# A change to a kernel

A Trainium2 kernel in raw Bass. Each change is traced through the code before it is run; then its result is given, and at the end why.

## The inputs

From the reference program:

~~~python
kernel_name = 'mk_adj_ffn_d4_adj_256_16a8cf'
~~~

The reference program's inputs, by name, type and shape:

~~~text
x: float32 [2708, 256]
adj: float32 [2708, 2708]
L0_gnn_W: float32 [256, 512]
L0_ffn_router_w: float32 [32, 256]
L0_ffn_router_b: float32 [32]
L0_ffn_W1: float32 [32, 256, 64]
L0_ffn_b1: float32 [32, 64]
L0_ffn_W2: float32 [32, 64, 256]
L0_ffn_b2: float32 [32, 256]
L1_gnn_W1: float32 [256, 256]
L1_gnn_b1: float32 [256]
L1_gnn_W2: float32 [256, 256]
L1_gnn_b2: float32 [256]
L1_gnn_W3: float32 [256, 256]
L1_gnn_b3: float32 [256]
L1_gnn_g1: float32 [256]
L1_gnn_be1: float32 [256]
L1_gnn_g2: float32 [256]
L1_gnn_be2: float32 [256]
L1_gnn_g3: float32 [256]
L1_gnn_be3: float32 [256]
L1_ffn_gate_w: float32 [256, 8]
L1_ffn_gate_b: float32 [8]
L1_ffn_W1: float32 [8, 256, 512]
L1_ffn_b1: float32 [8, 512]
L1_ffn_W2: float32 [8, 512, 256]
L1_ffn_b2: float32 [8, 256]
L2_gnn_W_proj: float32 [256, 256]
L2_gnn_b_proj: float32 [256]
L2_gnn_W_gcn: float32 [256, 256]
L2_gnn_b_gcn: float32 [256]
L2_ffn_Wg: float32 [256, 8]
L2_ffn_bg: float32 [8]
L2_ffn_bias: float32 [8]
L2_ffn_W1: float32 [8, 256, 512]
L2_ffn_b1: float32 [8, 512]
L2_ffn_W2: float32 [8, 512, 256]
L2_ffn_b2: float32 [8, 256]
L3_gnn_Wm: float32 [256, 256]
L3_gnn_al: float32 [64]
L3_gnn_ar: float32 [64]
L3_ffn_sW1: float32 [256, 256]
L3_ffn_sb1: float32 [256]
L3_ffn_sW2: float32 [256, 128]
L3_ffn_sb2: float32 [128]
L3_ffn_sW3: float32 [128, 256]
L3_ffn_sb3: float32 [256]
L3_ffn_eW1: float32 [4, 256, 128]
L3_ffn_eb1: float32 [4, 128]
L3_ffn_eW2: float32 [4, 128, 64]
L3_ffn_eb2: float32 [4, 64]
L3_ffn_eW3: float32 [4, 64, 256]
L3_ffn_eb3: float32 [4, 256]
L3_ffn_gW: float32 [256, 4]
L3_ffn_gb: float32 [4]
~~~

## The kernel

This version passes the check below. Parts that the changes do not touch are left out, as marked.

~~~python
from contextlib import ExitStack
import numpy as np
import concourse.bass as bass
from concourse import mybir
F32 = mybir.dt.float32
F16 = mybir.dt.float16
ALU = mybir.AluOpType
ACT = mybir.ActivationFunctionType
AX = mybir.AxisListType
N = 2708
D = 256
P = 128
KT = -(-N // P)
NP = KT * P
FT = D // P
CH = 6
CW = 452
NC = CH * CW
HALF = NC // 2
CPH = CH // 2
LAST = N - (KT - 1) * P
RING = 4
STEPS = 2 * KT
LN_EPS = 1e-5
# ... lines 25 to 36 stand in the diff
    _at += _n
NCOLS = _at
_ROWS = {}
_at = 0
for _name, _n in (("router_b", E0), ("L1_b1", D), ("L1_b2", D), ("L1_b3", D), ("gate_b", E1), ("bg", E1),
                  ("bias", E1), ("gb", E3), ("sb3", D)):
# ... lines 43 to 49 left out
ST = 512
def build(nc, io, stop=99):
    ctx = ExitStack()
    with ctx:
        def sb(name, shape, dt=F32):
            return ctx.enter_context(nc.sbuf_tensor(name, shape, dt))
# ... lines 56 to 59 left out
        xT = sb("xT", [P, FT, NP])
        R1 = sb("R1", [P, FT * NP])
        nT = R1[:, :].rearrange("p (f n) -> p f n", f=FT)
        XH = sb("XH", [P, FT, NP], F16)
        XL = sb("XL", [P, FT, NP], F16)
        R2 = sb("R2", [P, KT * D])
        HH = R2[:, 0:KT * P].bitcast(F16).rearrange("p (k d) -> p k d", k=KT)
        HL = R2[:, KT * P:KT * D].bitcast(F16).rearrange("p (k d) -> p k d", k=KT)
        BIG = sb("BIG", [P, 16768])
# ... lines 69 to 71 left out
        cnt = BIG[:, 2 * RING * HALF + NP:2 * RING * HALF + NP + NC]
        etmp = sb("etmp", [P, 2, CW])
# ... lines 74 to 81 stand in the diff
        rowl = sb("rowl", [1, NROWS], F16)
# ... lines 83 to 90 stand in the diff
        meanf = sb("meanf", [P, P])
        ones16 = sb("ones16", [1, 512], F16)
        rev = sb("rev", [P, E0])
# ... lines 94 to 96 left out
        sm = sb("sm", [P, 4, KT, 1])
        gv = sb("gv", [P, 5, KT * HEADS])
        gm = sb("gm", [P, 2, HEADS])
        ps = ctx.enter_context(nc.psum_tensor("ps", [P, 8, 512], F32))
        scratch = nc.dram_tensor("adj_split", (2, KT, P, 2, HALF), F16).ap()
        ln_d = R2[:, 0:4 * CW].rearrange("p (u f n) -> p u f n", u=2, f=FT)
        ln_sq = R2[:, 4 * CW:8 * CW].rearrange("p (u f n) -> p u f n", u=2, f=FT)
# ... lines 104 to 114 stand in the diff
        def dyn(start, size):
            return slice(start, start + size) if isinstance(start, int) else bass.DynSlice(start, size)
        sems, counts = {}, {}
        class Stage:
            def __init__(self, kind, **totals):
# ... lines 120 to 129 left out
            def at(self, n):
                return self.base[n]
            def end(self, n):
                return self[n], self.base[n] + self.totals[n]
        def after(eng, *stages):
            for st in stages:
                for s, v in st.done:
                    eng.wait_ge(s, v)
        def mm3(pe, out, ah, al, bh, bl, start=False, stop=False):
# ... lines 139 to 160 stand in the diff
            v.wait_ge(LC["v"], 9)
            v.tensor_tensor(rowl[:, :], rowsf[:, :], rowh[:, :], ALU.subtract).then_inc(LC["v"], 1)
            v.tensor_tensor(b2l[:, :, :].rearrange("p a b -> p (a b)"), b2f[:, :],
                            b2h[:, :, :].rearrange("p a b -> p (a b)"), ALU.subtract).then_inc(LC["v"], 1)
        WS = Stage("w", ld0=0, ld1=0, hi=0, lo=0)
        wblocks = [0]
        class Split:
            def __init__(self, src, hi, lo, n, before, width=ST):
# ... lines 169 to 172 left out
            def loop(self, eng, body):
                with eng.Fori(0, self.n // 2) as g:
                    for u in range(2):
                        body(2 * g + u, 2 * g + u + self.base, u, g + self.base // 2)
            def sp(self, sp):
                after(sp, *self.before)
                def body(b, m, u, turn):
                    sp.wait_ge(WS["lo"], m + 1)
                    sp.dma_start(stage[:, u, 0:self.width], self.src[:, dyn(b * self.width, self.width)]).then_inc(WS[f"ld{u}"], 16)
# ... lines 182 to 226 left out
                v.sem_inc(s["lo"], 2)
# ... lines 228 to 248 left out
                    v.tensor_tensor(XL[:, :, chunk(c)], y, XH[:, :, chunk(c)], ALU.subtract).then_inc(s["lo"], 1)
# ... lines 250 to 278 left out
            def __init__(self, name, w, before, row=None, scaled=False):
                self.st = Stage("tok", mm=KT, hi=KT, lo=KT + 2)
                self.w, self.before, self.row, self.scaled = w, before, row, scaled
                self.done = [self.st.end("lo")]
            def loop(self, eng, body):
                with eng.Fori(0, KT // 2) as g:
                    for u in range(2):
                        body(2 * g + u, u)
            def pe(self, pe):
                after(pe, *self.before)
                pe.sem_inc(self.st["lo"], 2)
# ... lines 290 to 321 left out
            def __init__(self, name, w, before, kind, bias=None):
                self.st = Stage("feat", mm=CH, t=CH * (kind == "tanh"), hi=CH * (kind == "tanh"), ev=CH + 2)
                self.w, self.before, self.kind, self.bias = w, before, kind, bias
                self.done = [self.st.end("ev")]
            def loop(self, eng, body):
                with eng.Fori(0, CH // 2) as g:
                    for u in range(2):
                        body(2 * g + u, u)
# ... lines 330 to 526 left out
                def low(n, u):
                    v.wait_ge(s["hi"], s.at("hi") + n + 1)
                    v.tensor_tensor(pair[:, u, 1, :], a32[:, u, :], pair[:, u, 0, :], ALU.subtract)\
                     .then_inc(s["lo"], 1)
# ... lines 531 to 584 left out
        class Dinv:
            def __init__(self, before):
                self.st = Stage("dinv", pad=1, sq=1, r=1, mm=1, ev=1)
                self.before = before
                self.done = [(self.st["ev"], 1)]
            def dve(self, v):
                after(v, *self.before)
                s = self.st
                v.memset(dgb[:, N:NP], 1.0).then_inc(s["pad"], 1)
                v.wait_ge(s["mm"], 1)
                v.tensor_copy(dinv[:, :], ps[:, 7, 0:KT]).then_inc(s["ev"], 1)
            def act(self, act):
# ... lines 597 to 599 left out
                act.activation(dgb[:, :], dgb[:, :], ACT.Exp, scale=-0.5).then_inc(self.st["r"], 1)
# ... lines 601 to 605 left out
                mm.then_inc(self.st["mm"], 1)
        gate_links = [0]
        class Gates:
# ... lines 609 to 619 stand in the diff
                for b in range(2):
                    with pe.Fori(0, KT // 2) as g:
# ... lines 622 to 627 left out
                        for i, r in enumerate(self.rows):
                            a, n = _ROWS[r]
                            pe.matmul(out, ones16[:, 0:P], rowh[:, a:a + n], start=False, stop=False)
# ... lines 631 to 636 stand in the diff
                    if g >= 2:
# ... lines 638 to 641 left out
                    mm.then_inc(s["tr"], 1)
            def act(self, act):
                s = self.st
                L, M = self.view(0), self.view(1)
                if self.kind in ("softmax", "soft2"):
                    act.wait_ge(s["a"], s.at("a") + 1)
                    act.activation(M, M, ACT.Exp).then_inc(s["a"], 1)
# ... lines 649 to 655 stand in the diff
                       .then_inc(s["hi"], 1)
            def dve(self, v):
                s, E = self.st, self.E
                shape = [P, KT, E]
                def link(op):
                    gate_links[0] += 1
                    op.then_inc(s["v"], 1)
                    v.wait_ge(s["v"], gate_links[0])
                after(v, *self.before)
                L, M, K1, K2, F1, C = (self.view(i) for i in range(6))
                hk = KT // 2
                v.wait_ge(s["lg"], s.at("lg") + KT)
# ... lines 668 to 671 left out
                def bc(x):
                    return x.to_broadcast(shape)
# ... lines 674 to 680 left out
                m1, m2 = sm[:, 0, :, :], sm[:, 1, :, :]
                if self.kind == "argmax":
                    first_max(L, m1, C)
                else:
                    if self.kind in ("softmax", "soft2"):
                        link(v.tensor_reduce(m1, L, AX.X, ALU.max))
                        link(v.tensor_tensor(M, L, bc(m1), ALU.subtract))
                        v.sem_inc(s["a"], 1)
                        v.wait_ge(s["a"], s.at("a") + 2)
                        link(v.tensor_reduce(sm[:, 3, :, :], M, AX.X, ALU.add))
                        link(v.reciprocal(sm[:, 3, :, :], sm[:, 3, :, :]))
                        link(v.tensor_tensor(L, M, bc(sm[:, 3, :, :]), ALU.mult))
# ... lines 693 to 702 stand in the diff
                        v.wait_ge(s["a"], s.at("a") + 2 + 2 * (self.kind == "soft2"))
# ... lines 704 to 712 stand in the diff
                    v.wait_ge(s["hi"], s.at("hi") + g + 1)
# ... lines 714 to 831 stand in the diff
                self.before = before
                self.done = [(self.st["out"], 3 * HEADS)]
# ... lines 834 to 837 left out
            def rows(h):
# ... lines 839 to 849 left out
            A = BIG[:, 12 * THIRD:14 * THIRD].rearrange("p (u n) -> p u n", u=2)
# ... lines 851 to 918 left out
                def body(t, u):
                    act.wait_ge(s["mm"], t + 1)
                    act.activation(self.ht[:, dyn(t, 1), :], ps[:, 4 + u:5 + u, 0:D], ACT.Copy).then_inc(s["fr"], 1)
# ... lines 922 to 956 left out
            def pool(self, pool):
                s = self.st
                pool.wait_ge(s["mx"], 1)
                pool.partition_all_reduce(gm[:, 1, :], gm[:, 0, :], P, bass.bass_isa.ReduceOp.max).then_inc(s["ar"], 1)
            def dve(self, v):
                s = self.st
                links = [0]
                def link(op):
                    links[0] += 1
                    op.then_inc(s["v"], 1)
                    v.wait_ge(s["v"], links[0])
# ... lines 968 to 980 left out
                M = gm[:, 1, :].rearrange("p (o h) -> p o h", o=1).to_broadcast([P, KT, HEADS])
# ... lines 982 to 1031 left out
        class FFN3:
            def __init__(self, name, before):
                self.st = Stage("last", bc=0, hm=0, ha=0, hw=0, hi=0, lo=0, yd=0, ev=0)
                self.before = before
                self.done = [(self.st["ev"], CH + 1)]
# ... lines 1037 to 1105 left out
            def dve(self, v):
                after(v, *self.before)
                s = self.st
                with v.Fori(0, CH) as c:
                    for i in range(9):
                        src = self.a[:, i, :]
                        if i >= 7:
# ... lines 1113 to 1115 left out
                            v.tensor_tensor(src, self.a[:, i, :], ps[:, 3 + i - 7, 0:CW], ALU.mult).then_inc(s["hw"], 1)
                        v.wait_ge(s["hi"], c * 9 + i + 1)
                        v.tensor_tensor(self.lo[:, i, :], src, self.hi[:, i, :], ALU.subtract).then_inc(s["lo"], 1)
# ... lines 1119 to 1124 left out
        def add(stage):
            plan.append(stage)
            return stage
        B = [LC]
        w = add(Split(io["w0"], WH, WLo, WL // WB, [LC], WB))
        last = [w, LC]
        def go(cls, name, *args, **kw):
            nonlocal last
            st = add(cls(name, *args, before=last, **kw))
            last = [st]
# ... lines 1135 to 1150 stand in the diff
            last = [w] + last
        def network():
# ... lines 1153 to 1156 left out
            go(Product, "pr0", "split")
            if stop == 0:
# ... lines 1159 to 1165 stand in the diff
            go(LN, "ln1a", xT)
            go(TokenLinear, "tl1a", 0, row="L1_b1", scaled=True)
# ... lines 1168 to 1199 left out
        class AddN:
            def __init__(self, name, before):
                self.st, self.before = Stage("addn", v=1), before
                self.done = [(self.st["v"], 1)]
            def dve(self, v):
                after(v, *self.before)
                v.tensor_tensor(xT[:, :, 0:NC], xT[:, :, 0:NC], nT[:, :, 0:NC], ALU.add).then_inc(self.st["v"], 1)
# ... lines 1207 to 1214 left out
        def _(sp):
            sp.sem_inc(WS["lo"], 2)
            const_sp(sp)
            run(sp, "sp")
            after(sp, *last)
            sp.dma_start(io["out"], xT[:, :, 0:NC]).then_inc(out_done, 16)
# ... lines 1221 to 1226 stand in the diff
            const_dve(v)
            run(v, "dve")
# ... lines 1229 to 1239 left out
def _column(v):
    return np.asarray(v).reshape(-1, P).T
def layout(i):
# ... lines 1243 to 1245 left out
    xT = np.zeros((D, NP), f32)
# ... lines 1247 to 1256 left out
    for n, E, H in ((0, E0, H0), (1, E1, H1), (2, E1, H1)):
# ... lines 1258 to 1262 left out
        eW2[e, :, (e % 2) * HF:(e % 2 + 1) * HF] = i["L3_ffn_eW2"][e]
    a["f3"] = _pad(np.concatenate([
# ... lines 1265 to 1276 stand in the diff
    b2 = np.zeros((P, 4, D), f32)
    for n, k in enumerate(("L0_ffn_b2", "L1_ffn_b2", "L2_ffn_b2", "L3_ffn_eb3")):
        b2[:i[k].shape[0], n] = i[k]
# ... lines 1280 to 1288 stand in the diff
    a["ones16"] = np.ones((1, 512), np.float16)
    return a
def kernel(**inputs):
# ... lines 1292 to 1295 left out
    io = {k[3:]: nc.dram_tensor(k, v.shape, mybir.dt.from_np(v.dtype), kind="ExternalInput").ap()
          for k, v in arrays.items()}
    io["out"] = nc.dram_tensor("out_xT", (P, FT, NC), F32, kind="ExternalOutput").ap()
# ... lines 1299 to 1302 left out
~~~

## The check

Each version is built for the chip and then run in the instruction-level simulator with its race detector on. The run must end, and the outputs must be finite and agree with the reference within bounds. A version can fail by a data race, a semaphore race, a deadlock, NaN or inf, wrong values, a read of memory that it has not written, or a refusal by the build. The simulator fills memory that was never written with NaN and refuses most reads of bytes that still belong to an earlier tile.

## Change 1, to the kernel above

~~~diff
--- before.py
+++ after.py
@@ -25,12 +25,18 @@
 HEADS, HF = 4, 64
 THIRD = 2 * CW
 TOPK_ROWS = 700
+U32, I32 = mybir.dt.uint32, mybir.dt.int32
+def expert_tiles(E, A):
+    n = (A * NP + E * (P - 1)) // P
+    return n + n % 2
 E0, H0 = 32, 64
 E1, H1 = 8, 512
 E3 = 4
+TILES = {E0: expert_tiles(E0, 1), E1: expert_tiles(E1, 2)}
+SLOTS = P * max(TILES.values())
 _COLS = {}
 _at = 0
-for _name, _n in (("L0_b1", 16), ("L1_b1", 32), ("L2_b1", 32), ("g1", 2), ("be1", 2), ("g2", 2), ("be2", 2),
+for _name, _n in (("L0_b1", E0), ("L0_half", E0), ("L1_b1", 32), ("L2_b1", 32), ("g1", 2), ("be1", 2), ("g2", 2), ("be2", 2),
                   ("g3", 2), ("be3", 2), ("gb1", 2), ("b_proj", 2), ("b_gcn", 2), ("sb1", 2), ("eb1", 4),
                   ("sb2", 1), ("eb2", 2)):
     _COLS[_name] = _at
@@ -74,8 +80,8 @@
         WH = sb("WH", [P, WL], F16)
         WLo = sb("WLo", [P, WL], F16)
         stage = sb("stage", [P, 2, ST])
-        cwh = sb("cwh", [P, NP], F16)
-        cwl = sb("cwl", [P, NP], F16)
+        cwh = R1[:, 0:NP // 2].bitcast(F16)
+        cwl = R1[:, NP // 2:NP].bitcast(F16)
         cols = sb("cols", [P, NCOLS])
         rowsf = BIG[0:1, 0:NROWS]
         rowh = sb("rowh", [1, NROWS], F16)
@@ -83,8 +89,19 @@
         b2f = BIG[:, NROWS:NROWS + 4 * D]
         b2h = sb("b2h", [P, 4, D], F16)
         b2l = sb("b2l", [P, 4, D], F16)
-        sel2 = sb("sel2", [P, 16 * P], F16)
-        sel8 = sb("sel8", [P, E1 * P], F16)
+        selE = sb("selE", [P, E0 * P], F16)
+        sel2 = sb("sel2", [P, 2 * P], F16)
+        lt = sb("lt", [P, P], F16)
+        one2 = sb("one2", [P, P], F16)
+        ident16 = sb("ident16", [P, P], F16)
+        iota = sb("iota", [1, max(TILES.values())])
+        posu = sb("posu", [P, 2, KT], U32)
+        idx = sb("idx", [P, 2, 2], U32)
+        idg = sb("idg", [P, 2, 2], U32)
+        eid = sb("eid", [1, max(TILES.values())], I32)
+        rt = sb("rt", [P, 4, E0])
+        rt2 = sb("rt2", [1, max(TILES.values()), 1])
+        rti = sb("rti", [P, 2, E0], I32)
         sel4f = sb("sel4f", [P, HEADS * P])
         ident = sb("ident", [P, P])
         onesf = sb("onesf", [P, P])
@@ -104,11 +121,21 @@
         ln_sd = R2[:, 8 * CW:10 * CW].rearrange("p (u n) -> p u n", u=2)
         ln_r2 = R2[:, 10 * CW:12 * CW].rearrange("p (u n) -> p u n", u=2)
         LG = KT * E0
-        lg = [R2[:, i * LG:(i + 1) * LG] for i in range(6)]
-        hact = R1[:, 0:4 * CW].rearrange("p (t n) -> p t n", t=4)
-        hwt = R1[:, 4 * CW:8 * CW].rearrange("p (t n) -> p t n", t=4)
-        hh = R1[:, 8 * CW:10 * CW].bitcast(F16).rearrange("p (t n) -> p t n", t=4)
-        hl = R1[:, 10 * CW:12 * CW].bitcast(F16).rearrange("p (t n) -> p t n", t=4)
+        lg = [R2[:, i * LG:(i + 1) * LG] for i in range(8)]
+        def work(at, n, dt=F32):
+            v = R1[:, at:at + n]
+            return v if dt == F32 else v.bitcast(dt)
+        row = work(0, 512, F16).rearrange("p (u n) -> p u n", u=2)
+        xg = work(512, 512, F16).rearrange("p (u n) -> p u n", u=2)
+        xf = work(1024, 512, F16).rearrange("p (u i n) -> p u i n", u=2, i=4)
+        hact = work(1536, 1024).rearrange("p (u t n) -> p u t n", u=2, t=4)
+        hh = work(2560, 512, F16).rearrange("p (u t n) -> p u t n", u=2, t=4)
+        hl = work(3072, 512, F16).rearrange("p (u t n) -> p u t n", u=2, t=4)
+        yo = work(3584, 512).rearrange("p (u n) -> p u n", u=2)
+        yg = work(4096, 1024).rearrange("p (u a n) -> p u a n", u=2, a=2)
+        zt = work(5120, 512).rearrange("p (u n) -> p u n", u=2)
+        xs_dram = nc.dram_tensor("expert_rows", (SLOTS, 2 * D), F16).ap()
+        ys_dram = nc.dram_tensor("expert_out", (SLOTS, D), F32).ap()
         block = ctx.enter_context(nc.Block())
         def chunk(c, w=CW):
             return bass.DynSlice(c * CW, w) if not isinstance(c, int) else slice(c * CW, c * CW + w)
@@ -139,22 +166,27 @@
             pe.matmul(out, ah, bh, start=start, stop=False)
             pe.matmul(out, ah, bl, start=False, stop=False)
             return pe.matmul(out, al, bh, start=False, stop=stop)
-        LC = Stage("const", ld=0, v=0)
+        LC = Stage("const", ld=0, v=0, cl=0)
         small = [(cols[:, :], "cols"), (rowsf[:, :], "rows"), (b2f[:, :], "b2"), (sel2[:, :], "sel2"),
-                 (sel8[:, :], "sel8"), (sel4f[:, :], "sel4f"), (ident[:, :], "ident"), (rev[:, :], "rev"),
+                 (selE[:, :], "selE"), (lt[:, :], "lt"), (one2[:, :], "one2"), (ident16[:, :], "ident16"),
+                 (iota[:, :], "iota"), (sel4f[:, :], "sel4f"), (ident[:, :], "ident"), (rev[:, :], "rev"),
                  (ones16[:, :], "ones16"), (al_bc[:, :, :], "al"), (xT[:, :, :], "xT")]
-        LC.done = [(LC["ld"], 16 * len(small)), (LC["v"], 11)]
+        LC.done = [(LC["ld"], 16 * len(small)), (LC["v"], 11), (LC["cl"], 16)]
         def const_sp(sp):
             for dst, name in small:
                 sp.dma_start(dst, io[name]).then_inc(LC["ld"], 16)
+        def clear_slots(act):
+            act.wait_ge(LC["v"], 6)
+            act.dma_start(xs_dram.rearrange("(t p) n -> p t n", p=P),
+                          row[:, 0:1, :].to_broadcast([P, SLOTS // P, 2 * D])).then_inc(LC["cl"], 16)
         def const_dve(v):
             v.memset(onesf[:, :], 1.0).then_inc(LC["v"], 1)
             v.memset(meanf[:, :], 1.0 / D).then_inc(LC["v"], 1)
             v.memset(eps[:, :], LN_EPS).then_inc(LC["v"], 1)
             v.memset(XH[:, :, NC:NP], 0.0).then_inc(LC["v"], 1)
             v.memset(XL[:, :, NC:NP], 0.0).then_inc(LC["v"], 1)
-            v.memset(cwh[:, :], 0.0).then_inc(LC["v"], 1)
-            v.memset(cwl[:, :], 0.0).then_inc(LC["v"], 1)
+            v.memset(row[:, 0, :], 0.0).then_inc(LC["v"], 1)
+            v.memset(idx[:, :, :], 0).then_inc(LC["v"], 1)
             v.wait_ge(LC["ld"], 16 * len(small))
             v.tensor_copy(rowh[:, :], rowsf[:, :]).then_inc(LC["v"], 1)
             v.tensor_copy(b2h[:, :, :].rearrange("p a b -> p (a b)"), b2f[:, :]).then_inc(LC["v"], 1)
@@ -609,11 +641,14 @@
             def __init__(self, name, E, w, rows, kind, before):
                 self.groups = -(-KT // 4)
                 self.st = Stage("gate", lg=KT, v=0, a={"argmax": 0, "softmax": 2, "top2": 2, "soft2": 4}[kind], cw=1,
-                                tr=self.groups, hi=self.groups, lo=self.groups)
+                                mk=1, rk=1, tr=self.groups, hi=self.groups, lo=self.groups)
                 self.E, self.w, self.rows, self.kind, self.before = E, w, rows, kind, before
-                self.done = [self.st.end("lo")]
+                self.routed = kind != "soft2"
+                self.done = [self.st.end("cw" if self.routed else "lo")]
             def view(self, i, e=None):
                 return lg[i][:, 0:KT * self.E].rearrange("p (t e) -> p t e", e=self.E)
+            def mask16(self):
+                return lg[0][:, 0:KT * self.E // 2].bitcast(F16)
             def pe(self, pe):
                 after(pe, *self.before)
                 s, E = self.st, self.E
@@ -631,6 +666,15 @@
                             mm = pe.matmul(out, ones16[:, 0:P], rowl[:, a:a + n], start=False,
                                            stop=i == len(self.rows) - 1)
                         mm.then_inc(s["lg"], 1)
+                if self.routed:
+                    pe.wait_ge(s["mk"], s.at("mk") + 1)
+                    n = KT // 2 * E
+                    for b in range(2):
+                        pe.matmul(ps[:, 2 + b, 0:n], lt[:, :], self.mask16()[:, b * n:(b + 1) * n], start=True, stop=True)
+                        mm = pe.matmul(ps[:, 4 + b, 0:n], one2[:, :], self.mask16()[:, b * n:(b + 1) * n],
+                                       start=True, stop=True)
+                    mm.then_inc(s["rk"], 1)
+                    return
                 pe.wait_ge(s["cw"], s.at("cw") + 1)
                 cw = self.view(5)
                 for g in range(self.groups):
@@ -649,7 +693,7 @@
                 if self.kind in ("top2", "soft2"):
                     act.wait_ge(s["a"], s.at("a") + 1 + 2 * (self.kind == "soft2"))
                     act.activation(sm[:, 3, :, :], sm[:, 3, :, :], ACT.Exp).then_inc(s["a"], 1)
-                for g in range(self.groups):
+                for g in range(0 if self.routed else self.groups):
                     n = min(4 * P, NP - 4 * P * g)
                     act.wait_ge(s["tr"], s.at("tr") + g + 1)
                     act.activation(cwh[0:self.E, 4 * P * g:4 * P * g + n], ps[0:self.E, 2 + g % 2, 0:n], ACT.Copy)\
@@ -693,10 +737,7 @@
                     first_max(L, m1, C)
                     link(v.scalar_tensor_tensor(M, C, -3.0e38, L, ALU.mult, ALU.add))
                     first_max(M, m2, F1)
-                    if self.kind == "softmax":
-                        link(v.tensor_tensor(C, C, F1, ALU.add))
-                        link(v.tensor_tensor(C, C, L, ALU.mult))
-                    else:
+                    if self.kind != "softmax":
                         ex = sm[:, 3, :, :]
                         link(v.tensor_tensor(ex, m2, m1, ALU.subtract))
                         v.sem_inc(s["a"], 1)
@@ -704,9 +745,14 @@
                         link(v.tensor_scalar(m1, ex, 1.0, None, ALU.add))
                         link(v.reciprocal(m1, m1))
                         link(v.tensor_tensor(m2, ex, m1, ALU.mult))
-                        link(v.tensor_tensor(C, C, bc(m1), ALU.mult))
-                        link(v.tensor_tensor(F1, F1, bc(m2), ALU.mult))
-                        link(v.tensor_tensor(C, C, F1, ALU.add))
+                if self.routed:
+                    self.slots(v, link)
+                    return
+                link(v.tensor_tensor(C, C, bc(m1), ALU.mult))
+                link(v.tensor_tensor(F1, F1, bc(m2), ALU.mult))
+                link(v.tensor_tensor(C, C, F1, ALU.add))
+                link(v.memset(cwh, 0.0))
+                link(v.memset(cwl, 0.0))
                 v.sem_inc(s["cw"], 1)
                 for g in range(self.groups):
                     n = min(4 * P, NP - 4 * P * g)
@@ -714,118 +760,324 @@
                     cs = slice(4 * P * g, 4 * P * g + n)
                     v.tensor_tensor(cwl[0:E, cs], ps[0:E, 2 + g % 2, 0:n], cwh[0:E, cs], ALU.subtract)\
                      .then_inc(s["lo"], 1)
-        class FFN:
-            def __init__(self, name, E, hid, b1, b2, func, before, relu_out=False):
-                n = CH * (hid // P)
-                self.st = Stage("ffn", hm=n, ha=n + 4, hw=n + 4, hi=n, lo=n + 4, yy=n + 4, yev=CH + 1)
-                self.E, self.T, self.G = E, hid // P, hid // (4 * P)
-                self.hid, self.b1, self.b2, self.func, self.before, self.relu_out = hid, b1, b2, func, before, relu_out
-                self.done = [self.st.end("yev")]
+            def slots(self, v, link):
+                s, E = self.st, self.E
+                two = self.kind != "argmax"
+                T, S, S2, F1, C, K = (self.view(i) for i in (1, 3, 6, 4, 5, 2))
+                hk, n = KT // 2, KT // 2 * E
+                m16 = self.mask16().rearrange("p (t e) -> p t e", e=E)
+                if two:
+                    v.tensor_tensor(m16, C, F1, ALU.add).then_inc(s["mk"], 1)
+                else:
+                    v.tensor_copy(m16, C).then_inc(s["mk"], 1)
+                def scan(src, a, b, size, part):
+                    step = 1
+                    while step < size:
+                        link(v.tensor_copy(part(a, 0, step), part(src, 0, step)))
+                        link(v.tensor_tensor(part(a, step, size), part(src, step, size),
+                                             part(src, 0, size - step), ALU.add))
+                        src, a, b = a, b, a
+                        step *= 2
+                    return src
+                v.wait_ge(s["rk"], s.at("rk") + 1)
+                for b in range(2):
+                    op = v.tensor_copy(T[:, b * hk:(b + 1) * hk, :],
+                                       ps[:, 4 + b, 0:n].rearrange("p (t e) -> p t e", e=E))
+                link(op)
+                upto = scan(T, S, S2, KT, lambda x, i, j: x[:, i:j, :])
+                link(v.tensor_scalar(rti[:, 0:1, 0:E], upto[:, KT - 1:KT, :], float(P - 1), None, ALU.add))
+                link(v.tensor_scalar(rti[:, 1, 0:E], rti[:, 0, 0:E], 7, None, ALU.logical_shift_right))
+                tiles = rt[:, 0, 0:E]
+                link(v.tensor_copy(tiles, rti[:, 1, 0:E]))
+                ends = scan(tiles, rt[:, 1, 0:E], rt[:, 2, 0:E], E, lambda x, i, j: x[:, i:j])
+                first = rt[:, 3, 0:E]
+                link(v.tensor_tensor(first, ends, tiles, ALU.subtract))
+                link(v.tensor_tensor(upto, upto, T, ALU.subtract))
+                link(v.scalar_tensor_tensor(upto, first.rearrange("p (o e) -> p o e", o=1).to_broadcast([P, KT, E]),
+                                            float(P), upto, ALU.mult, ALU.add))
+                for b in range(2):
+                    part = upto[:, b * hk:(b + 1) * hk, :]
+                    op = v.tensor_tensor(part, part, ps[:, 2 + b, 0:n].rearrange("p (t e) -> p t e", e=E), ALU.add)
+                link(op)
+                for a, onehot in enumerate((C, F1) if two else (C,)):
+                    link(v.tensor_tensor(K, onehot, upto, ALU.mult))
+                    link(v.tensor_reduce(sm[:, 2, :, :], K, AX.X, ALU.add))
+                    link(v.tensor_copy(posu[:, a:a + 1, :].rearrange("p a t -> p t a"), sm[:, 2, :, :]))
+                J = TILES[E]
+                cmp = R2[0:1, 4 * LG:4 * LG + J * E].rearrange("p (j e) -> p j e", e=E)
+                link(v.tensor_tensor(cmp, iota[:, 0:J].rearrange("p (j o) -> p j o", o=1).to_broadcast([1, J, E]),
+                                     ends[0:1, :].rearrange("p (o e) -> p o e", o=1).to_broadcast([1, J, E]),
+                                     ALU.is_ge))
+                link(v.tensor_reduce(rt2[:, 0:J, :], cmp, AX.X, ALU.add))
+                v.tensor_scalar(eid[:, 0:J].rearrange("p (j o) -> p j o", o=1), rt2[:, 0:J, :], float(E - 1), None,
+                                ALU.min).then_inc(s["cw"], 1)
+        def by_two(eng, body):
+            for u in range(2):
+                body(u, u, 0)
+            with eng.Fori(1, KT // 2) as g:
+                for u in range(2):
+                    body(2 * g + u, u, g)
+        def again(turn):
+            return not isinstance(turn, int) or turn > 0
+        class Scatter:
+            def __init__(self, name, A, before):
+                n = 16 * A * (KT // 2)
+                self.st = Stage("scat", go=KT, tr=KT, row=KT + 2, ix=KT, sc0=n, sc1=n)
+                self.A, self.before = A, before
+                self.done = [self.st.end("sc0"), self.st.end("sc1")]
+            def pe(self, pe):
+                after(pe, *self.before)
+                s = self.st
+                pe.sem_inc(s["row"], 2)
+                def body(t, u, g):
+                    pe.wait_ge(s["row"], s.at("row") + t + 1)
+                    for i in range(4):
+                        x = (XH, XL)[i // 2][:, i % 2, dyn(t * P, P)]
+                        mm = pe.transpose(ps[:, u, 0:D].bitcast(F16)[:, i * P:(i + 1) * P], x, ident16[:, :])
+                    mm.then_inc(s["tr"], 1)
+                by_two(pe, body)
+            def act(self, act):
+                after(act, *self.before)
+                s, n = self.st, 16 * self.A
+                def body(t, u, g):
+                    act.wait_ge(s["tr"], s.at("tr") + t + 1)
+                    if again(g):
+                        act.wait_ge(s[f"sc{u}"], s.at(f"sc{u}") + n * g)
+                    act.activation(row[:, u, :], ps[:, u, 0:D].bitcast(F16), ACT.Copy).then_inc(s["row"], 1)
+                by_two(act, body)
+            def dve(self, v):
+                after(v, *self.before)
+                s, n = self.st, 16 * self.A
+                def body(t, u, g):
+                    if again(g):
+                        v.wait_ge(s[f"sc{u}"], s.at(f"sc{u}") + n * g)
+                    v.tensor_copy(idx[:, u, 0:self.A], posu[:, 0:self.A, dyn(t, 1)].rearrange("p a o -> p (a o)"))\
+                     .then_inc(s["ix"], 1)
+                by_two(v, body)
+            def pool(self, pool):
+                after(pool, *self.before)
+                s = self.st
+                def body(t, u, g):
+                    pool.wait_ge(s["row"], s.at("row") + t + 3)
+                    pool.wait_ge(s["ix"], s.at("ix") + t + 1)
+                    pool.sem_inc(s["go"], 1)
+                    for a in range(self.A):
+                        pool.indirect_dma_start(
+                            xs_dram[:, :], bass.IndirectOffsetOnAxis(ap=idx[:, u, a:a + 1], axis=0), row[:, u, :], None
+                        ).then_inc(s[f"sc{u}"], 16)
+                by_two(pool, body)
+        class Experts:
+            def __init__(self, name, E, hid, b1, b2, func):
+                self.J, self.E, self.HT = TILES[E], E, max(1, hid // E // P)
+                J, n = self.J, 16 * (TILES[E] // 2)
+                self.st = Stage("ex", xg0=n, xg1=n, t3=J + 2, xf=J + 2, hm=J + 2, ha=J + 2, hi=J, lo=J + 2, ym=J + 2,
+                                yo=J + 2, st0=n + 16, st1=n + 16)
+                self.hid, self.b1, self.b2, self.func = hid, b1, b2, func
+                self.done = [self.st.end("st0"), self.st.end("st1")]
                 n = 4 * hid
                 self.wh = BIG[:, 0:n // 2].bitcast(F16)
                 self.wl = BIG[:, n // 2:n].bitcast(F16)
                 self.nw = n
+            def loop(self, eng, body):
+                with eng.Fori(0, self.J // 2 - 1) as g:
+                    body(2 * g + 1, 1, g)
+                    body(2 * g + 2, 0, g + 1)
+            def sp(self, sp):
+                after(sp, *self.before)
+                s = self.st
+                def load(j, u):
+                    sp.wait_ge(s["t3"], s.at("t3") + j + 1)
+                    sp.dma_start(xg[:, u, :], xs_dram[dyn(j * P, P), :]).then_inc(s[f"xg{u}"], 16)
+                def store(j, u):
+                    sp.wait_ge(s["yo"], s.at("yo") + j + 3)
+                    sp.dma_start(ys_dram[dyn(j * P, P), :], yo[:, u, :]).then_inc(s[f"st{u}"], 16)
+                for j in range(4):
+                    load(j, j % 2)
+                with sp.Fori(0, self.J // 2 - 2) as g:
+                    for u in range(2):
+                        load(2 * g + 4 + u, u)
+                        store(2 * g + u, u)
+                for j in range(self.J - 4, self.J):
+                    store(j, j % 2)
             def pe(self, pe):
                 after(pe, *self.before)
-                s, E, T = self.st, self.E, self.T
+                s, E, HT = self.st, self.E, self.HT
                 W1h = self.wh[:, 0:2 * self.hid].rearrange("p (f h) -> p f h", f=FT)
                 W1l = self.wl[:, 0:2 * self.hid].rearrange("p (f h) -> p f h", f=FT)
-                W2h = self.wh[:, 2 * self.hid:].rearrange("p (t d) -> p t d", t=T)
-                W2l = self.wl[:, 2 * self.hid:].rearrange("p (t d) -> p t d", t=T)
-                pe.sem_inc(s["ha"], 4)
-                pe.sem_inc(s["hw"], 4)
-                pe.sem_inc(s["yy"], 4)
-                pe.sem_inc(s["lo"], 4)
-                pe.sem_inc(s["yev"], 1)
-                with pe.Fori(0, CH) as c:
-                    def h(g, t):
-                        m = c * T + 4 * g + t
-                        tile = 4 * g + t
-                        pe.wait_ge(s["ha"], s.at("ha") + m + 1)
-                        if E == E0:
-                            pe.wait_ge(s["hw"], s.at("hw") + m + 3)
-                        elif t % 2 == 0:
-                            pe.wait_ge(s["hw"], s.at("hw") + m + 2)
+                W2h = self.wh[:, 2 * self.hid:].rearrange("p (t d) -> p t d", d=D)
+                W2l = self.wl[:, 2 * self.hid:].rearrange("p (t d) -> p t d", d=D)
+                for n in ("t3", "xf", "hm", "ha", "lo", "ym", "yo"):
+                    pe.sem_inc(s[n], 2)
+                for u in range(2):
+                    pe.sem_inc(s[f"st{u}"], 16)
+                def expert(j):
+                    e = pe.value_load(eid[0:1, dyn(j, 1)], min_val=0, max_val=E - 1)
+                    return e, (e // 2 if E == E0 else e * HT)
+                def turn(j, u, g):
+                    pe.wait_ge(s[f"xg{u}"], s.at(f"xg{u}") + 16 * g + 16)
+                    pe.wait_ge(s["xf"], s.at("xf") + j + 1)
+                    for i in range(4):
+                        mm = pe.transpose(ps[:, u, 0:D].bitcast(F16)[:, i * P:(i + 1) * P],
+                                          xg[:, u, i * P:(i + 1) * P], ident16[:, :])
+                    mm.then_inc(s["t3"], 1)
+                def hidden(j, u):
+                    e, t0 = expert(j)
+                    pe.wait_ge(s["xf"], s.at("xf") + j + 3)
+                    pe.wait_ge(s["ha"], s.at("ha") + j + 1)
+                    for t in range(HT):
                         for f in range(FT):
-                            w = dyn(tile * P, P)
-                            mm = mm3(pe, ps[:, t, 0:CW], W1h[:, f, w], W1l[:, f, w],
-                                     XH[:, f, chunk(c)], XL[:, f, chunk(c)], start=f == 0, stop=f == FT - 1)
-                        if E == E0:
-                            mm = pe.matmul(ps[:, 6 + t % 2, 0:CW], sel2[:, dyn(tile * P, P)], cwh[:, chunk(c)],
-                                           start=True, stop=True)
-                        elif t % 2 == 0:
-                            for i, cw in enumerate((cwh, cwl)):
-                                mm = pe.matmul(ps[:, 6 + t // 2, 0:CW], sel8[:, dyn(g * P, P)], cw[:, chunk(c)],
-                                               start=i == 0, stop=i == 1)
-                        mm.then_inc(s["hm"], 1)
-                    def y(g, t, stop=False):
-                        m = c * T + 4 * g + t
-                        pe.wait_ge(s["lo"], s.at("lo") + m + 5)
-                        for f in range(FT):
-                            fs = slice(f * P, (f + 1) * P)
-                            mm = mm3(pe, ps[:, 4 + f, 0:CW], W2h[:, 4 * g + t, fs], W2l[:, 4 * g + t, fs],
-                                     hh[:, t, :], hl[:, t, :], stop=stop)
-                        mm.then_inc(s["yy"], 1)
-                    h(0, 0)
-                    pe.wait_ge(s["yev"], s.at("yev") + c + 1)
-                    h(0, 1)
-                    for f in range(FT):
-                        fs = slice(f * P, (f + 1) * P)
-                        mm3(pe, ps[:, 4 + f, 0:CW], b2h[:, self.b2, fs], b2l[:, self.b2, fs],
-                            cwh[:, chunk(c)], cwl[:, chunk(c)], start=True)
-                    with pe.Fori(0, self.G - 1) as g:
-                        h(g, 2)
-                        y(g, 0)
-                        h(g, 3)
-                        y(g, 1)
-                        h(g + 1, 0)
-                        y(g, 2)
-                        h(g + 1, 1)
-                        y(g, 3)
-                    g = self.G - 1
-                    h(g, 2)
-                    y(g, 0)
-                    h(g, 3)
-                    y(g, 1)
-                    y(g, 2)
-                    y(g, 3, True)
+                            w = dyn((t0 + t) * P, P)
+                            mm = mm3(pe, ps[:, 2 + u, t * P:(t + 1) * P], W1h[:, f, w], W1l[:, f, w],
+                                     xf[:, u, f, :], xf[:, u, 2 + f, :], start=f == 0, stop=f == FT - 1)
+                    mm.then_inc(s["hm"], 1)
+                def result(j, u):
+                    e, t0 = expert(j)
+                    pe.wait_ge(s["lo"], s.at("lo") + j + 3)
+                    pe.wait_ge(s["yo"], s.at("yo") + j + 1)
+                    out = ps[:, 4 + u, 0:D]
+                    for t in range(HT):
+                        mm3(pe, out, hh[:, u, t, :], hl[:, u, t, :], W2h[:, t0 + t, :], W2l[:, t0 + t, :], start=t == 0)
+                    sel = selE[:, dyn(e * P, P)]
+                    pe.matmul(out, sel, b2h[:, self.b2, :], start=False, stop=False)
+                    pe.matmul(out, sel, b2l[:, self.b2, :], start=False, stop=True).then_inc(s["ym"], 1)
+                def body(j, u, g):
+                    turn(j + 1, 1 - u, g + u)
+                    hidden(j, u)
+                    result(j - 1, 1 - u)
+                turn(0, 0, 0)
+                turn(1, 1, 0)
+                hidden(0, 0)
+                self.loop(pe, body)
+                J = self.J
+                hidden(J - 1, 1)
+                result(J - 2, 0)
+                result(J - 1, 1)
             def act(self, act):
                 after(act, *self.before)
-                s, T = self.st, self.T
-                with act.Fori(0, CH) as c:
-                    with act.Fori(0, self.G) as g:
-                        for t in range(4):
-                            m = c * T + 4 * g + t
-                            act.wait_ge(s["hm"], s.at("hm") + m + 1)
-                            act.wait_ge(s["hw"], s.at("hw") + m + 1)
-                            act.activation(hact[:, t, :], ps[:, t, 0:CW], self.func,
-                                           bias=cols[:, dyn(self.b1 + 4 * g + t, 1)]).then_inc(s["ha"], 1)
-                            act.wait_ge(s["hw"], s.at("hw") + m + 5)
-                            act.wait_ge(s["yy"], s.at("yy") + m + 1)
-                            act.activation(hh[:, t, :], hwt[:, t, :], ACT.Copy).then_inc(s["hi"], 1)
+                s, E, HT = self.st, self.E, self.HT
+                def turned(j, u):
+                    act.wait_ge(s["t3"], s.at("t3") + j + 3)
+                    act.wait_ge(s["hm"], s.at("hm") + j + 1)
+                    act.activation(xf[:, u, :, :].rearrange("p i n -> p (i n)"), ps[:, u, 0:D].bitcast(F16), ACT.Copy)\
+                       .then_inc(s["xf"], 1)
+                def hidden(j, u):
+                    e = act.value_load(eid[0:1, dyn(j, 1)], min_val=0, max_val=E - 1)
+                    act.wait_ge(s["hm"], s.at("hm") + j + 3)
+                    act.wait_ge(s["lo"], s.at("lo") + j + 1)
+                    for t in range(HT):
+                        sc = cols[:, dyn(e + _COLS["L0_half"], 1)] if E == E0 else 1.0
+                        op = act.activation(hact[:, u, t, :], ps[:, 2 + u, t * P:(t + 1) * P], self.func,
+                                            bias=cols[:, dyn(e * HT + (self.b1 + t), 1)], scale=sc)
+                    op.then_inc(s["ha"], 1)
+                    act.wait_ge(s["ha"], s.at("ha") + j + 3)
+                    act.wait_ge(s["ym"], s.at("ym") + j + 1)
+                    act.activation(hh[:, u, 0:HT, :], hact[:, u, 0:HT, :], ACT.Copy).then_inc(s["hi"], 1)
+                def body(j, u, g):
+                    turned(j + 1, 1 - u)
+                    hidden(j, u)
+                turned(0, 0)
+                turned(1, 1)
+                hidden(0, 0)
+                self.loop(act, body)
+                hidden(self.J - 1, 1)
             def dve(self, v):
                 after(v, *self.before)
-                s, T = self.st, self.T
-                with v.Fori(0, CH) as c:
-                    with v.Fori(0, self.G) as g:
-                        for t in range(4):
-                            m = c * T + 4 * g + t
-                            bank = 6 + (t % 2 if self.E == E0 else t // 2)
-                            v.wait_ge(s["ha"], s.at("ha") + m + 5)
-                            v.wait_ge(s["lo"], s.at("lo") + m + 1)
-                            v.tensor_tensor(hwt[:, t, :], hact[:, t, :], ps[:, bank, 0:CW], ALU.mult)\
-                             .then_inc(s["hw"], 1)
-                            v.wait_ge(s["hi"], s.at("hi") + m + 1)
-                            v.tensor_tensor(hl[:, t, :], hwt[:, t, :], hh[:, t, :], ALU.subtract)\
-                             .then_inc(s["lo"], 1)
-                    v.wait_ge(s["yy"], s.at("yy") + c * T + T + 4)
+                s, HT = self.st, self.HT
+                def low(j, u):
+                    v.wait_ge(s["hi"], s.at("hi") + j + 1)
+                    v.tensor_tensor(hl[:, u, 0:HT, :], hact[:, u, 0:HT, :], hh[:, u, 0:HT, :], ALU.subtract)\
+                     .then_inc(s["lo"], 1)
+                def result(j, u, g):
+                    v.wait_ge(s["ym"], s.at("ym") + j + 3)
+                    v.wait_ge(s[f"st{u}"], s.at(f"st{u}") + 16 * g + 16)
+                    v.tensor_copy(yo[:, u, :], ps[:, 4 + u, 0:D]).then_inc(s["yo"], 1)
+                def body(j, u, g):
+                    result(j - 1, 1 - u, g + u - 1 if isinstance(j, int) else g)
+                    low(j, u)
+                low(0, 0)
+                with v.Fori(0, self.J // 2 - 1) as g:
+                    result(2 * g, 0, g)
+                    low(2 * g + 1, 1)
+                    result(2 * g + 1, 1, g)
+                    low(2 * g + 2, 0)
+                J = self.J
+                result(J - 2, 0, J // 2 - 1)
+                low(J - 1, 1)
+                result(J - 1, 1, J // 2 - 1)
+        class Combine:
+            def __init__(self, name, A, before):
+                n = 16 * A * (KT // 2)
+                self.st = Stage("comb", go=KT, ix=KT, g0=n, g1=n, za=KT, z=KT + 2, zt=KT + 2, out=KT + 2)
+                self.A, self.before = A, before
+                self.done = [self.st.end("out")]
+            def pool(self, pool):
+                after(pool, *self.before)
+                s = self.st
+                def body(t, u, g):
+                    pool.wait_ge(s["ix"], s.at("ix") + t + 1)
+                    pool.wait_ge(s["z"], s.at("z") + t + 1)
+                    pool.sem_inc(s["go"], 1)
+                    for a in range(self.A):
+                        pool.indirect_dma_start(
+                            yg[:, u, a, :], None, ys_dram[:, :], bass.IndirectOffsetOnAxis(ap=idg[:, u, a:a + 1], axis=0)
+                        ).then_inc(s[f"g{u}"], 16)
+                by_two(pool, body)
+            def pe(self, pe):
+                after(pe, *self.before)
+                s = self.st
+                for n in ("z", "zt", "out"):
+                    pe.sem_inc(s[n], 2)
+                def body(t, u, g):
+                    pe.wait_ge(s["z"], s.at("z") + t + 3)
+                    pe.wait_ge(s["out"], s.at("out") + t + 1)
                     for f in range(FT):
-                        x = xT[:, f, chunk(c)]
-                        if self.relu_out:
-                            op = v.scalar_tensor_tensor(x, ps[:, 4 + f, 0:CW], 0.0, x, ALU.max, ALU.add)
-                        else:
-                            op = v.tensor_tensor(x, x, ps[:, 4 + f, 0:CW], ALU.add)
-                    op.then_inc(s["yev"], 1)
+                        mm = pe.transpose(ps[:, 6 + u, f * P:(f + 1) * P], zt[:, u, f * P:(f + 1) * P], ident[:, :])
+                    mm.then_inc(s["zt"], 1)
+                by_two(pe, body)
+            def dve(self, v):
+                after(v, *self.before)
+                s, A = self.st, self.A
+                def indices(t, u, g):
+                    if again(g):
+                        v.wait_ge(s[f"g{u}"], s.at(f"g{u}") + 16 * A * g)
+                    v.tensor_copy(idg[:, u, 0:A], posu[:, 0:A, dyn(t, 1)].rearrange("p a o -> p (a o)"))\
+                     .then_inc(s["ix"], 1)
+                def weigh(t, u, g):
+                    v.wait_ge(s[f"g{u}"], s.at(f"g{u}") + 16 * A * (g + 1))
+                    v.wait_ge(s["zt"], s.at("zt") + t + 1)
+                    z = zt[:, u, :]
+                    if A == 1:
+                        v.tensor_scalar(z, yg[:, u, 0, :], 0.0, None, ALU.max).then_inc(s["z"], 1)
+                        return
+                    v.tensor_scalar(z, yg[:, u, 0, :], sm[:, 0, dyn(t, 1), 0], None, ALU.mult).then_inc(s["za"], 1)
+                    v.wait_ge(s["za"], s.at("za") + t + 1)
+                    v.scalar_tensor_tensor(z, yg[:, u, 1, :], sm[:, 1, dyn(t, 1), 0], z, ALU.mult, ALU.add)\
+                     .then_inc(s["z"], 1)
+                def add(t, u):
+                    v.wait_ge(s["zt"], s.at("zt") + t + 3)
+                    x = xT[:, :, dyn(t * P, P)]
+                    v.tensor_tensor(x, x, ps[:, 6 + u, 0:D].rearrange("p (f n) -> p f n", f=FT), ALU.add)\
+                     .then_inc(s["out"], 1)
+                indices(0, 0, 0)
+                indices(1, 1, 0)
+                weigh(0, 0, 0)
+                indices(2, 0, 1)
+                with v.Fori(0, (KT - 4) // 2) as g:
+                    weigh(2 * g + 1, 1, g)
+                    indices(2 * g + 3, 1, g + 1)
+                    add(2 * g, 0)
+                    weigh(2 * g + 2, 0, g + 1)
+                    indices(2 * g + 4, 0, g + 2)
+                    add(2 * g + 1, 1)
+                h = KT // 2
+                weigh(KT - 3, 1, h - 2)
+                indices(KT - 1, 1, h - 1)
+                add(KT - 4, 0)
+                weigh(KT - 2, 0, h - 1)
+                add(KT - 3, 1)
+                weigh(KT - 1, 1, h - 1)
+                add(KT - 2, 0)
+                add(KT - 1, 1)
         class GAT:
             def __init__(self, name, before):
                 self.st = Stage("gat", fr=0, mm=0, ht=0, v=0, mx=0, ar=0, e=0, ex=0, tr=0, qt=0, qmm=0, qb=0, a0=0, a1=0, mk=0, pp=0, gg=0, used=0, ev=0, den=0, inv=0, out=0, nt=0)
@@ -1135,16 +1387,18 @@
             return st
         def finished(i):
             return stop <= i
-        def ffn_layer(i, E, hid, gw, rows, kind, func, wname, b1, b2, relu_out=False):
+        def ffn_layer(i, E, hid, gw, rows, kind, func, wname, b1, b2):
             nonlocal last
-            f = FFN(f"ffn{i}", E, hid, b1, b2, func, last, relu_out)
-            sp = add(Split(io[wname], f.wh, f.wl, f.nw // ST, last))
+            A = 1 if kind == "argmax" else 2
+            ex = Experts(f"ffn{i}", E, hid, b1, b2, func)
+            sp = add(Split(io[wname], ex.wh, ex.wl, ex.nw // ST, last))
             ln = go(LN, f"ln{i}b", xT)
-            last = [ln]
-            gts = add(Gates(f"gate{i}", E, gw, rows, kind, before=[ln]))
-            f.before = [gts, sp]
-            add(f)
-            last = [f]
+            go(Gates, f"gate{i}", E, gw, rows, kind)
+            go(Scatter, f"sc{i}", A)
+            ex.before = last + [sp]
+            add(ex)
+            last = [ex]
+            go(Combine, f"co{i}", A)
         def small_weights(i):
             nonlocal last
             w = add(Split(io[f"w{i}"], WH, WLo, WL // WB, last, WB))
@@ -1159,7 +1413,7 @@
                 return
             st = add(Dinv(last))
             last = [st] + last
-            ffn_layer(0, E0, E0 * H0, 4 * D, ["router_b"], "argmax", ACT.Relu, "f0", _COLS["L0_b1"], 0, True)
+            ffn_layer(0, E0, E0 * H0, 4 * D, ["router_b"], "argmax", ACT.Relu, "f0", _COLS["L0_b1"], 0)
             if stop == 1:
                 return
             small_weights(1)
@@ -1221,6 +1475,7 @@
             sp.wait_ge(out_done, 16)
         @block.scalar
         def _(act):
+            clear_slots(act)
             run(act, "act")
         @block.vector
         def _(v):
@@ -1265,12 +1520,16 @@
         _lay(i["L3_ffn_sW1"], 2), _lay(i["L3_ffn_sW2"], 2), _lay(i["L3_ffn_sW3"], 1),
         _lay(i["L3_ffn_eW1"].transpose(1, 0, 2).reshape(D, 512), 2), _lay(eW2.reshape(4 * P, P), 4),
         _lay(i["L3_ffn_eW3"].reshape(4 * HF, D), 2)], 1), W3N)
-    vectors = [i["L0_ffn_b1"], i["L1_ffn_b1"], i["L2_ffn_b1"]]
+    vectors = [i["L1_ffn_b1"], i["L2_ffn_b1"]]
     for n in (1, 2, 3):
         vectors += [i[f"L1_gnn_g{n}"], i[f"L1_gnn_be{n}"]]
     vectors += [i["L1_gnn_b1"], i["L2_gnn_b_proj"], i["L2_gnn_b_gcn"], i["L3_ffn_sb1"], i["L3_ffn_eb1"],
                 i["L3_ffn_sb2"], i["L3_ffn_eb2"]]
-    a["cols"] = np.ascontiguousarray(np.concatenate([_column(v) for v in vectors], 1))
+    b1, half = np.zeros((P, E0), f32), np.zeros((P, E0), f32)
+    for e in range(E0):
+        at = slice(e % 2 * H0, (e % 2 + 1) * H0)
+        b1[at, e], half[at, e] = i["L0_ffn_b1"][e], 1.0
+    a["cols"] = np.ascontiguousarray(np.concatenate([b1, half] + [_column(v) for v in vectors], 1))
     a["rows"] = np.concatenate([i[k] for k in (
         "L0_ffn_router_b", "L1_gnn_b1", "L1_gnn_b2", "L1_gnn_b3", "L1_ffn_gate_b", "L2_ffn_bg", "L2_ffn_bias",
         "L3_ffn_gb", "L3_ffn_sb3")])[None, :]
@@ -1280,9 +1539,13 @@
     a["b2"] = b2.reshape(P, 4 * D)
     al = np.stack([np.tile(i["L3_gnn_al"], HEADS), np.tile(i["L3_gnn_ar"], HEADS)])
     a["al"] = np.ascontiguousarray(np.broadcast_to(al, (P, 2, D)))
-    m = np.arange(16 * P)
-    a["sel2"] = (m[None, :] // HF == np.arange(P)[:, None]).astype(np.float16)
-    a["sel8"] = (np.arange(E1 * P)[None, :] // P == np.arange(P)[:, None]).astype(np.float16)
+    p = np.arange(P)[:, None]
+    a["sel2"] = (np.arange(2 * P)[None, :] // HF == p).astype(np.float16)
+    a["selE"] = (np.arange(E0 * P)[None, :] // P == p).astype(np.float16)
+    a["lt"] = (p < np.arange(P)[None, :]).astype(np.float16)
+    a["one2"] = np.ones((P, P), np.float16)
+    a["ident16"] = np.eye(P, dtype=np.float16)
+    a["iota"] = np.arange(max(TILES.values()), dtype=f32)[None, :]
     a["sel4f"] = (np.arange(HEADS * P)[None, :] // P == np.arange(P)[:, None]).astype(f32)
     a["ident"] = np.eye(P, dtype=f32)
     a["rev"] = np.ascontiguousarray(np.broadcast_to(E0 - np.arange(E0, dtype=f32), (P, E0)))
~~~

### Trace

1. The diff, hunk by hunk.
 - Constants: `TILES` and `SLOTS`. KT = 22, NP = 2816. E0: (2816+32·127)//128 = 53, made 54. E1: (5632+8·127)//128 = 51, made 52. SLOTS = 6912.
 - `cwh`/`cwl` move into R1[0:2816]. New SBUF tables are `selE`, `lt`, `one2`, `ident16`, `iota`, `posu`, `idx`, `idg`, `eid`, `rt`, `rt2`, `rti`.
 - `lg` grows to 8 views. R1 is carved into `row`…`zt`. Two DRAM tensors, `xs_dram` and `ys_dram`, are added.
 - Const stage: `cl` semaphore, `clear_slots` on the scalar queue, memsets of `row` and `idx`.
 - Gates: rank matmuls into banks 2 to 5, then `slots` on Vector.
 - `FFN` is replaced by `Scatter`, `Experts` and `Combine`; `ffn_layer` is rewired; host arrays change.

2. Sizes. R1 holds FT·NP = 5632 words per partition; `zt` ends at 5120+512 = 5632, an exact fit. R2 holds 22·256 = 5632 words; `LG` = 22·32 = 704 and 8·704 = 5632, also exact. `cmp` starts at 4·704 = 2816 and needs 54·32 = 1728, ending at 4544. This covers views 4, 5 and part of 6 for E0. For E1, `LG` is still 704 while a view uses 176; 52·8 = 416 fits view 4. Is something live overwritten? C and F1 are consumed by the linked `posu` reductions before; `ends` lives in `rt`, so nothing live is lost.

3. SBUF total. Removed: `cwh`, `cwl` 2·5632 = 11264 B, old `sel2` 4096, `sel8` 2048, in all 17408 B. Added: `selE` 8192, `sel2` 512, `lt`, `one2`, `ident16` 768, `iota`, `eid`, `rt2` 648, `posu` 176, `idx`, `idg` 32, `rt` 512, `rti` 256, about 11.1 KB; extra `cols` 48·4 = 192 B replaces the 16. The total falls.

4. Constant count. Vector memsets: onesf, meanf, eps, XH, XL, row, idx = 7; copies rowh and b2h = 9, which `v.wait_ge(LC["v"], 9)` expects; the two subtracts give 11. `clear_slots` waits `LC["v"] >= 6`. Is `row` written by the sixth increment? Vector is FIFO per the Trainium skill, and the sixth increment is the `row` memset's own. Each of the six preceding operations ends in order, so 6 covers `row`.

5. `clear_slots` DMA source: `row[:, 0:1, :].to_broadcast([P, 54, 512])`. `row` is f16 [P,2,512]; destination is [128,54,512], 54·128 = 6912. Descriptors: 54·8 per engine, far below 65,535. R1 is `nT` for LN and `LC.done` includes `cl` at 16; `last = [w, LC]` orders the first stages after it. `w` itself is Split(before [LC]). Closed. The small-load list has no entry writing R1.

6. `cwh` operands. `cwh` is now an AP, and `v.memset(cwh, 0.0)` occurs only for soft2. `Gates` for soft2 is layer 2's kind or layer 3's; the layer that uses it sits in omitted lines. With `routed = kind != "soft2"`, soft2 (E3 = 4) is used by FFN3 with `sel2`. R1[0:2816] holds `nT` for f = 0, which an LN writes; Does LN still read it? Gates follows LN through `before`. If the gate uses only XH/XL, no later reader of `nT` is harmed; FFN3 lies in omitted lines, and `self.a` there is not shown in R1. `AddN` reads `nT` only between other stages.

7. Gates mask path. Vector writes `m16` in lg[0], which is L (logits). For argmax, `first_max(L, m1, C)` is linked and C = view 5; L is dead afterward. For top2 L is dead after M was formed. For softmax L is the weights; m1 and m2 are kept in `sm[:,0]`, `sm[:,1]`. The mask is written f16 without a `link`, but PE waits on `mk`. PE reads `n = 11·E` = 352 columns per half; banks 2 to 5 hold 352 fp32 ≤ 512. `mask16` for E0 has 704 f16, in 352 words. Layout t,e is contiguous, matching halves of 11 tiles.
 The logits were read from PSUM after `lg` reached KT. Were banks 2 to 5 in use by logits? Vector has copied them before deriving C, so the rank writes come after.

8. `slots` scan. For KT = 22: steps 1, 2, 4, 8, 16, buffers T→S, then src=S, a=S2, b=S. On the next trip src=S2, a=S. Views: T=1, S=3, S2=6. T is never overwritten, needed by `upto - T`. The copy and the add are both linked. `upto` ends as S (five passes: S, S2, S, S2, S). For E = 32: 5 passes from `tiles` alternating rt1, rt2. For E1: 3 passes. `first` = rt3. Fine.
 `sm[:,2]` is scratch; m1, m2 at indices 0 and 1 survive for Combine.

9. Counting. `rti[:,0:1,0:E]` ← upto[last]+127 as fp32 output cast to int32, exact. Then `logical_shift_right` by 7 on int32 with immediate 7. The Trainium skill says bit-vector mode takes immediates as raw 32-bit patterns; the builder encodes it for an integer tensor, and shifts by literal 7 are a plain instruction form. All partitions agree because `one2` is all ones, giving column totals on every partition. `lt[p, m] = p < m` is lhsT, so out[m] counts p<m: strict rank. Padding tokens 2708…2815 are counted too: their XH/XL columns were zeroed only from NC=2712, and N..NC are handled as before; every token has a position, in line with A·NP in `expert_tiles`.
 Worst-case tiles: E0 sum ceil ≤ 53 ≤ 54. `eid` counts ends ≤ j, min E−1. Good.

10. Cross-stage data: `eid` reaches PE and Scalar through `value_load`; Gates.done is `cw`; the final `eid` op increments it. In-order Vector completion covers `posu`. Is `cw` total 1? Routed: one increment. `tr`, `hi`, `lo` totals remain groups for routed gates although never incremented. Does `Stage` base accumulate per kind "gate"? Bases advance by 6 for routed instances, but real `tr` would lag. For soft2 coming after routed gates: `act.wait_ge(s["tr"], s.at("tr") + g + 1)` would need 3·6+1 with zero increments. Likewise `mk`, `rk` are not incremented for soft2, harmless if it is last. The base computation sits in the omitted lines of `Stage.__init__`; `self.base[n]` and `self.totals[n]` show it. `a` totals depend on kind, and `mm=CH, t=CH*(kind == "tanh")` in the feature stage shows that totals a base is reckoned from must equal real increments.

11. Is that so? Semaphores are keyed by kind ("gate") and `end` returns `base + totals`, so `counts` is shared across stages of the same name; WS with totals 0 uses running `wblocks`, and `gate_links` is a global running count because v=0. That global counter proves the "gate" semaphores are shared between instances. Hence routed layers 0, 1, 2 advance the `tr` base by 6 each, whether or not something increments them. The routed branch in `pe` ends with `return` before the `tr` loop; `act` runs `range(0)`; `slots` increments only `mk`, `cw`, v. No `sem_inc` for `tr`, `hi` or `lo` is printed.

12. Is a soft2 gate built after them? `kind` keys and `soft2` code persist, E3's logits `gb` row exists, and FFN3 still needs `cwh`. FFN3 is the last layer, so its gate waits `tr >= 18+1` on Scalar. PE's side: soft2 first waits `cw`, base 3, then increments `tr` from 0 to at most 6. The `g >= 2` wait in the PE loop (line partly omitted) probably waits on `lo`, also at base 18.

13. Could the base be built otherwise? A stage allocating fresh semaphores would make `at` needless, and `link` would use a local list as GAT does with v=0 and `links = [0]`; GAT occurs once. The 256-semaphore limit also favours sharing. The one open point is the omitted Stage body.

14. Other places, briefly. Experts' loops: J=54, sp loads 4+2·25 = 54, stores 50+4 = 54; `xg` reuse for load j waits `t3` at j+1 with 2 pre-increments, i.e. turn j−2 done. `st{u}` pre-increment 16 gives n+16. DVE loop: 26 trips, results 0..51, then 52, 53. The orders balance. Scatter `row` waits `sc{u}`; Combine's `idg` waits for gathers. By `Scatter`, `row` overlaps old `nT`, LN finished. These close.

15. Weighing: the stale `tr`/`hi`/`lo` totals on routed gates are met on every schedule once the soft2 gate starts: Scalar waits for 19 where at most 6 can come, PE and Vector then wait too. The forecast is a hang in the last layer, conditional only on the shared bases.

Verdict before the run: it deadlocks (chance of passing: 22 in 100).

### Result

The version deadlocked.

~~~text
DeadlockException: Deadlock detected!
simulate(): machine quiescent with 7 timeline(s) still parked — deadlock:
  Core 0: DVE waits for an instruction of its own.
  The program has branches, so an instruction said to be still to come may never run.
  Core 0: DVE is stuck at I-6398 (TensorScalarPtr, kernel.py:1054): comb_za (Sem183) is 1 and must be >= 23. DVE I-6418 (TensorScalarPtr, kernel.py:1052) would add 1, but comes 7 instructions after this wait, on the same engine; 10 more instructions would add to it.
  Core 0: PL is stuck at I-8697 (RegisterAlu, just before kernel.py:1021): comb_ix (Sem180) is 24 and must be >= 25. DVE I-6400 (TensorCopy, kernel.py:1043) would add 1, but comes 1 instruction after I-6398, where DVE is stuck; 9 more instructions would add to it.
  Core 0: SP is stuck at I-875 (RegisterMove, just after kernel.py:893): comb_out (Sem186) is 26 and must be >= 48. PE I-16239 (EventSemaphore, just before kernel.py:1034) would add 2, but comes 945 instructions after I-14145, where PE is stuck; 12 more instructions would add to it.
  Core 0: PE is stuck at I-14145 (EventSemaphore, just before kernel.py:1034): comb_z (Sem184) is 26 and must be >= 27. DVE I-6398 (TensorScalarPtr, kernel.py:1054) would add 1, but DVE is stuck at it; 12 more instructions would add to it.
  Core 0: ACT is stuck at I-2870 (EventSemaphore, just before kernel.py:286): w_lo (Sem106) is 58 and must be >= 62. PL I-8746 (TensorTensor, kernel.py:222) would add 1, but comes 22 instructions after I-8697, where PL is stuck; 7 more instructions would add to it.
~~~

## Trying a fix

DVE is the root: at I-6398 it waits for `comb_za` at 23 and finds 1. `Combine` declares `za=KT` for every `A`, but with `A == 1` `weigh` returns after incrementing only `z`. The first, argmax instance therefore adds nothing, yet moves the next base to 22. In the second instance token tile 0 adds 1 and waits for 22 + 0 + 1. PE (`comb_z` 26, needing 27), PL (`comb_ix` 24, needing 25) and SP (`comb_out` 26, needing 48) wait on DVE, ACT on PL. The added `za=KT` set it off. Totals that a base or an `end` is reckoned from must equal real increments, so `za` belongs only to `A == 2`; padding increments would merely imitate work. Step 11 named the same slip in `Gates`, not reached yet: routed gates never add `tr`, `hi`, `lo`, and soft2 never adds `mk`, `rk`.

~~~diff
--- before.py
+++ after.py
@@ -642,5 +642,7 @@
                 self.groups = -(-KT // 4)
                 self.st = Stage("gate", lg=KT, v=0, a={"argmax": 0, "softmax": 2, "top2": 2, "soft2": 4}[kind], cw=1,
-                                mk=1, rk=1, tr=self.groups, hi=self.groups, lo=self.groups)
+                                mk=int(kind != "soft2"), rk=int(kind != "soft2"),
+                                tr=self.groups * (kind == "soft2"), hi=self.groups * (kind == "soft2"),
+                                lo=self.groups * (kind == "soft2"))
                 self.E, self.w, self.rows, self.kind, self.before = E, w, rows, kind, before
                 self.routed = kind != "soft2"
@@ -1008,5 +1010,5 @@
             def __init__(self, name, A, before):
                 n = 16 * A * (KT // 2)
-                self.st = Stage("comb", go=KT, ix=KT, g0=n, g1=n, za=KT, z=KT + 2, zt=KT + 2, out=KT + 2)
+                self.st = Stage("comb", go=KT, ix=KT, g0=n, g1=n, za=KT * (A == 2), z=KT + 2, zt=KT + 2, out=KT + 2)
                 self.A, self.before = A, before
                 self.done = [self.st.end("out")]
~~~

The second `Combine` gets `za` base 0, so its first wait needs 1, which is already there; a later instance starts at the true 22. A soft2 gate after routed ones starts `tr`, `hi` and `lo` at 0, matching its real increments. Zero totals have a precedent in the feature stage. No memory or instruction is added. The risk left is code not yet reached: the two-expert weighing and the last layer, whose left-out lines may share `R1` with the moved `cwh` and `cwl`. Chance of passing: 82 in 100.

The patched version passed the check.

The pass confirms both new totals together in the simulator; neither hunk ran alone, so the `Gates` hunk is not proven to be needed, and the patched version was not run on a chip. The patch cures the fault: the accounting now follows the increments, with no wait dropped and no order added. It gives up no overlap and no part of the change. The printed lines show no other place to mend.

## Why change 1 failed

The rule comes from the code, and the message confirms it: bases accumulate over instances of one stage name, so a declared total has to equal what that instance really adds, wherever a wait of that instance or of a later one is reckoned from it. Semaphores counted by a running number, such as `v=0` with `gate_links`, stand outside the rule. Before the change the printed lines kept to it: gates of all kinds ran the `tr` loop, and totals that depend on the kind, such as `t=CH * (kind == "tanh")`, said so. A chip would hang too: the Trainium skill on debugging hangs names unsatisfiable semaphore waits as a cause.

The trace in hindsight. The outcome was reached by a wrong cause: steps 10 to 12 and 15 blame `tr` of a routed gate, but the run stopped earlier, at `za` in the second `Combine`.

Step 14 is false at "These close": it passes `Combine` without setting `za` against the `A == 1` return. Step 15 is false at "a hang in the last layer"; the hang comes in the second `Combine`.

Steps 11 and 13 inferred shared bases from the code, with the `Stage` body left out; the message settles that for `comb`. The `tr` fault named there was not reached by the failing run, and the patched version sets those totals to 0 for routed gates, so it was not seen by itself. The reading that a soft2 gate comes after routed ones rested on left-out lines.

To carry over. When stages share semaphores through accumulated bases, set each declared total against the increments of every branch, early returns included, for each instance in order of use.
